# A change to a kernel

A Trainium2 kernel in raw Bass. Each change is traced through the code before it is run; then its result is given, and at the end why.

## The inputs

From the reference program:

~~~python
kernel_name = 'mk_prb_d1_jaxref_r8_21e11b'
~~~

The reference program's inputs, by name, type and shape:

~~~text
L0_attn_x: float32 [8, 512, 128]
L0_attn_Wq: float32 [128, 128]
L0_attn_Wk: float32 [128, 128]
L0_attn_Wv: float32 [128, 128]
L0_attn_Wb: float32 [16, 128]
L0_attn_bb: float32 [16]
L0_attn_Wo: float32 [128, 128]
L0_attn_bo: float32 [128]
L0_attn_scale: float32 [128]
L0_ffn_g1: float32 [128]
L0_ffn_g2: float32 [128]
L0_ffn_wq: float32 [128, 1024]
L0_ffn_wk: float32 [128, 256]
L0_ffn_wv: float32 [128, 256]
L0_ffn_wo: float32 [1024, 128]
L0_ffn_router_w: float32 [128, 8]
L0_ffn_router_b: float32 [8]
L0_ffn_w1: float32 [8, 128, 256]
L0_ffn_w2: float32 [8, 128, 256]
L0_ffn_w3: float32 [8, 256, 128]
~~~

## The kernel

This version passes the check below. Parts that the changes do not touch are left out, as marked.

~~~python
import concourse.bass as bass
from concourse import mybir
from contextlib import ExitStack
F32 = mybir.dt.float32
F32R = mybir.dt.float32r
I32 = mybir.dt.int32
BF16 = mybir.dt.bfloat16
U32 = mybir.dt.uint32
ALU = mybir.AluOpType
ACT = mybir.ActivationFunctionType
AX = mybir.AxisListType
B, T, D = 8, 512, 128
P = 128
NT = T // P
LH, LD = 16, 8
HQ, HKV, HD = 16, 4, 64
G = HQ // HKV
E, HID = 8, 256
CAP = (B * T) // 8
SG = 4
NS = -(-(B * NT + E - 1) // SG) * SG
NG = NS // SG
EPS = 1e-6
LN_EPS = 1e-5
CONST = [("ident", P), ("mask_qk", P), ("upto", P), ("ones", P), ("pick_h", LH),
         ("pair_h", 64), ("iota", E), ("less", E), ("steps", B * NT), ("tiles", NS),
         ("cos_l", T), ("sin_l", T), ("cos_s", T), ("sin_s", T)]
COFF = {}
# ... lines 29 to 32 left out
NCONST = _at
ROWS = [("bb", LH), ("bo", D), ("scale", D), ("g2", D), ("router_b", E)]
ROFF = {}
# ... lines 36 to 39 left out
NROWS = _at
def body_steps():
    side = {n: [] for n in range(HQ)}
    def put(n, at, *steps):
        side[n] += [(at, st) for st in steps]
    def project(n, at, kind, rel, i):
        put(n, at, (kind, rel, i))
        put(n, at + 6, (kind + "R", rel, i))
        later, rel = (n + 1, rel) if n + 1 < HQ else (0, rel - 1)
        put(later, at + 2, (kind + "H", rel, i))
        put(later, at + 4, (kind + "L", rel, i))
# ... lines 51 to 80 left out
    put(9, 5, ("RB", -1, 0))
    put(11, 5, ("RC", -1, 0))
    put(12, 3, ("R2", -1, 0))
    put(6, 7, ("LNA", 1, 0))
    put(7, 5, ("LN", 1, 0))
# ... lines 86 to 98 left out
    put(1, 7, ("LB", 0, 0))
    put(2, 3, ("LP", 0, 3), ("LE", 0, 0))
    put(2, 7, ("LA", 0, 1))
    put(3, 1, ("EE", 0, 1))
    put(3, 7, ("LE", 0, 1))
    for e in range(LD):
        put(4 + e, 1, ("LK", 0, e))
# ... lines 106 to 118 left out
    for n in range(HQ):
        m, r = (n + 2, 0) if n + 2 < HQ else (n + 2 - HQ, 1)
        e, q = (n + 1, 0) if n + 1 < HQ else (0, 1)
        main = [[("M", r, (m, 0)), ("X", q, (e, NT - 1))], [("S", 0, (n, 0))],
                [("M", r, (m, 1)), ("X", r, (m, 0)), ("D", q, e)], [("S", 0, (n, 1))],
                [("M", r, (m, 2)), ("X", r, (m, 1))], [("S", 0, (n, 2))],
                [("M", r, (m, 3)), ("X", r, (m, 2))], []]
        if n % 2 == 0:
            main[7].append(("V", 0, n // 2 - 1) if n else ("V", -1, HQ // 2 - 1))
        for at, group in enumerate(main):
            steps += [x for a, x in side[n] if a == at]
# ... lines 130 to 132 left out
SIDE_DVE = ("V", "Q", "K", "XN", "BL", "LP", "ZD", "CN", "LY", "LG", "PC", "RK")
SIDE_ACT = ("XG", "VP", "LV", "LB", "ZR", "XF", "RR")
COUNTED = {
    "fill": SIDE_DVE + SIDE_ACT, "ed": SIDE_DVE, "ea": SIDE_ACT, "sc": ("M",), "mx": ("M",),
    "exp": ("X",), "rden": ("D",), "wr": ("D",), "tr": ("S",), "p": ("S",), "wo": ("WO",),
    "hi": ("XN", "XH", "QH", "KH"), "xl": ("XL",), "rot": ("QR", "KR"), "low": ("QL", "KL"),
    "var": ("LN", "LM", "H1S", "LYS"), "rstd": ("LN", "LM", "H1S", "LYS"), "norm": ("LNR", "LMR"),
    "xf": ("H1R",), "res": ("XR",), "elu": ("EE",), "eluexp": ("EE",), "lphi": ("LE",), "zbe": ("BX",),
    "beta": ("BE",), "wide": ("LR", "ZB"), "kv": ("LK",), "scan": ("LS", "ZS"), "seen": ("LO", "ZO"), "la": ("LYR",),
    "oh": ("G3",), "share": ("RK",), "top": ("LG",), "dif": ("DX",), "dexp": ("DX",), "pick": ("P3",), "rk": ("R2",),
}
class Order:
    def __init__(self):
        full = body_steps()
        self.steps, self.at, self.total = {}, {}, {}
# ... lines 148 to 158 left out
    def base(self, b, body, name):
        t = {k: v[name] for k, v in self.total.items()}
        if body == -1:
            return 0
        if body == 0:
            return t[-1]
        if body == 1:
            return b * t[1] + (t[-1] + t[0] - t[1])
        done = t[-1] + t[0] + (B - 2) * t[1]
        return done if body == B - 1 else done + t[B - 1]
    def value(self, b, body, name, kind, rel, i):
        own = self.at[body].get((name, kind, rel, i))
        if own is not None:
            return self.base(b, body, name) + own
        before = {0: (-1,), 1: (0, 1), B - 1: (1,), B: (B - 1,), -1: ()}[body]
        back = [self.total[q][name] - self.at[q][name, kind, rel + 1, i] for q in before
                if (name, kind, rel + 1, i) in self.at[q]]
        if not back:
            return None
        assert len(back) == len(before), (name, kind, rel, i)
        return self.base(b, body, name) - min(back)
    def last(self, body, name, steps):
        b = 2 if body == 1 else body
        counts = [(self.value(b, body, name, *st), st) for st in steps if st is not None and st[0] in COUNTED[name]]
        counts = [c for c in counts if c[0] is not None]
        return max(counts, key=lambda c: c[0])[1] if counts else None
    def ring(self, b, body):
        fills = {k: [st for st in self.steps[k] if st[0] in SIDE_DVE + SIDE_ACT] for k in self.steps}
        before = {0: -1, 1: 1, B - 1: 1, B: B - 1}.get(body)
        if body == 1 and b == 1:
            before = 0
        start = self.base(b, body, "fill") % 2
        lead = [(k, r - 1, i) for k, r, i in fills[before][-2:]] if before is not None else [None, None]
        both = lead + fills[body]
        return {st: ((start + n) % 2, both[n]) for n, st in enumerate(fills[body])}
def attention_kernel(nc, x, w_lin, w_lout, w_att, w_out, w_up, w_down, w_router, g1, rows, consts, out):
    ctx = ExitStack()
    with ctx:
        def sb(name, shape, dt=F32):
            return ctx.enter_context(nc.sbuf_tensor(name, shape, dt))
        def sem(name):
            return ctx.enter_context(nc.semaphore(name))
# ... lines 201 to 206 left out
        def const(name):
            a, w = COFF[name]
            return c_all[:, a:a + w]
        def row(name):
            a, w = ROFF[name]
            return rows_sb[:, a:a + w]
        cb = sb("cb", [P, 2 * P], BF16)
        ident_b, mask_qk_b = cb[:, 0:P], cb[:, P:2 * P]
        NW = HQ * HD + HKV * HD + HKV * HD
# ... lines 216 to 231 left out
        seen = lin_area[:, :].rearrange("p (e t) -> p e t", e=LD)
        rot = sb("rot", [P, 2, T])
        r_a = sb("r_a", [P, 2, T])
        r_m = sb("r_m", [P, 2, T])
        r_sin = sb("r_sin", [P, 2, T])
        r_swap = sb("r_swap", [P, 2, T])
        row_h = sb("row_h", [P, 2, T], F32R)
        row_l = sb("row_l", [P, 2, T], F32R)
        qk_l = sb("qk_l", [P, 2, T])
        ql, kl = qk_l[:, 0, :], qk_l[:, 1, :]
# ... lines 242 to 252 left out
        NQ = 8
# ... lines 254 to 256 left out
        NPT = P * (NT * (NT + 1) // 2)
        NH = 4
# ... lines 259 to 304 left out
        sorted_x = nc.dram_tensor("sorted_x", (NS * P, D), F32).ap()
        sorted_y = nc.dram_tensor("sorted_y", (NS * P, D), F32).ap()
        tokens_x = nc.dram_tensor("tokens_x", (B, P, NT * D), F32).ap()
        v_rows = nc.dram_tensor("v_rows", (P, T), F32).ap()
        partial = nc.dram_tensor("partial", (B, P, NT * D), F32).ap()
        bank = [ctx.enter_context(nc.psum_tensor(f"bank{i}", [P, 512], F32)) for i in range(8)]
# ... lines 311 to 318 left out
        s_ea = sem("s_ea")
# ... lines 320 to 322 left out
        s_res = sem("s_res")
        s_hi = sem("s_hi")
        s_xl = sem("s_xl")
        s_rot = sem("s_rot")
        s_swap = [sem("s_swap0"), sem("s_swap1")]
        s_row = [sem("s_row0"), sem("s_row1")]
        s_low = sem("s_low")
        s_zbe = sem("s_zbe")
        s_beta = sem("s_beta")
        s_elu = sem("s_elu")
        s_eluexp = sem("s_eluexp")
        s_lphi = sem("s_lphi")
        s_vst = sem("s_vst")
        s_vrep = sem("s_vrep")
        s_wide = sem("s_wide")
        s_kv = sem("s_kv")
        s_scan = sem("s_scan")
# ... lines 340 to 393 left out
        NLOAD, NLATE = 5, 3
        order = Order()
        WQ, WK, WV = 0, 1024, 1280
        POFF = [sum(T - P * i for i in range(j)) for j in range(NT)]
        QOFF = [sum(P * (i + 1) for i in range(qt)) for qt in range(NT)]
        PIECES = [[0], [1], [2, 3]]
        PROJ = ["Q0", "K0", "Q1", "Q2", "Q3", "Q4", "K1", "Q5", "Q6", "Q7"]
        ROWS_DMA = {"Q": 4, "K": 8}
        score_bank, turn_bank, wo_bank, side_bank = bank[0:3], bank[3:5], bank[5], bank[6:8]
        def bcast(ap, n):
            return ap.unsqueeze(2).to_broadcast([ap.shape[0], ap.shape[1], n])
        def tile(ap, n):
            return ap[:, n * P:(n + 1) * P]
        def when(eng, semaphore, value):
            if value is not None:
                eng.wait_ge(semaphore, value)
        def before(step, n, per_batch):
            k = step - n
            return (0, k) if k >= 0 else (-1, k + per_batch)
        def scored(b, rel, n, qt):
            return (((b + rel) * HQ + n) * NT + qt) % 3
        def turn_of(kind, i):
            return PROJ.index(f"{kind}{i}") % 2
        def swapped(b, rel, kind, i):
            k = PROJ.index(f"{kind}{i}")
            return s_swap[k % 2], 64 * ((b + rel) * len(PROJ) // 2 + k // 2 + 1)
        def in_rows(b, rel, kind, i, earlier=0):
            k = PROJ.index(f"{kind}{i}") - earlier
            per_batch = sum(ROWS_DMA[name[0]] for name in PROJ[k % 2::2])
            done = sum(ROWS_DMA[name[0]] for name in PROJ[k % 2:k + 1:2]) if k >= 0 else 0
            return s_row[k % 2], 16 * ((b + rel) * per_batch + done)
        def run_bodies(eng, body):
            body(-1, -1)
            body(0, 0)
            for b in range(1, B - 1):
                body(b, 1)
            body(B - 1, B - 1)
            body(B, B)
        @block.sync
        def _(sp):
# ... lines 434 to 443 left out
            def body(b, which):
                def at(name, kind, rel, i):
                    return order.value(b, which, name, kind, rel, i)
                for kind, rel, i in order.steps[which]:
# ... lines 448 to 452 left out
                    elif kind in ("Q", "K"):
                        sp.wait_ge(s_ed, at("ed", kind, rel, i))
                        r = turn_of(kind, i)
                        done, _ = swapped(b, rel, kind, i)
                        for to in range(0, P, HD // 2):
                            of = to ^ (HD // 2)
                            sp.dma_start(r_swap[to:to + HD // 2, r, :], r_sin[of:of + HD // 2, r, :]).then_inc(done, 16)
                    elif kind == "QL":
                        sp.wait_ge(s_low, at("low", kind, rel, i))
                        r = turn_of("Q", i)
                        done, _ = in_rows(b, rel, "Q", i)
                        a, o = 2 * i % NQ, (2 * i + 1) % NQ
                        sp.dma_start(qs[0:HD, a, :].bitcast(F32), row_h[0:HD, r, :].bitcast(F32)).then_inc(done, 16)
                        sp.dma_start(qs[HD:P, a, :].bitcast(F32), row_l[0:HD, r, :].bitcast(F32)).then_inc(done, 16)
                        sp.dma_start(qs[0:HD, o, :].bitcast(F32), row_l[HD:P, r, :].bitcast(F32)).then_inc(done, 16)
                        sp.dma_start(qs[HD:P, o, :].bitcast(F32), row_h[HD:P, r, :].bitcast(F32)).then_inc(done, 16)
                    elif kind == "KL":
                        sp.wait_ge(s_low, at("low", kind, rel, i))
                        r = turn_of("K", i)
                        done, _ = in_rows(b, rel, "K", i)
                        for a in range(2):
                            for to in (0, HD):
                                of = slice(a * HD, (a + 1) * HD)
                                sp.dma_start(kh[to:to + HD, 2 * i + a, :].bitcast(F32), row_h[of, r, :].bitcast(F32)).then_inc(done, 16)
                                sp.dma_start(klo[to:to + HD, 2 * i + a, :].bitcast(F32), row_l[of, r, :].bitcast(F32)).then_inc(done, 16)
                    elif kind == "LG":
                        sp.wait_ge(s_xf, at("xf", "H1R", rel, 0))
                        sp.dma_start(tokens_x[b - 1], xf[:, :, :].rearrange("p n d -> p (n d)")).then_inc(s_xfst, 16)
                    elif kind == "R2":
                        sp.wait_ge(s_rk, at("rk", "R2", rel, 0))
                        sp.dma_start(partial[b - 1], ob[:, :, :].rearrange("p n d -> p (n d)")).then_inc(s_out, 16)
                    elif kind == "LYR" and b + 2 < B:
# ... lines 485 to 495 left out
            sp.nop().then_inc(s_ysfree, 1)
            sp.wait_ge(s_scat, 16 * B * NT)
            sp.dma_start(xs, sxv[0]).then_inc(s_xs, 16)
            sp.wait_ge(s_xst, 1)
            sp.dma_start(xs, sxv[1]).then_inc(s_xs, 16)
            with sp.Fori(1, NG - 1) as i:
                sp.wait_ge(s_xst, i + 1)
                sp.dma_start(xs, sxv[i + 1]).then_inc(s_xs, 16)
                sp.wait_ge(s_ys, i)
                sp.dma_start(syv[i - 1], ys[:, :, :]).then_inc(s_yst, 16)
                sp.wait_ge(s_yst, 16 * i)
                sp.nop().then_inc(s_ysfree, 1)
            for i in (NG - 1, NG):
                sp.wait_ge(s_ys, i)
                sp.dma_start(syv[i - 1], ys[:, :, :]).then_inc(s_yst, 16)
                if i < NG:
                    sp.wait_ge(s_yst, 16 * i)
                    sp.nop().then_inc(s_ysfree, 1)
            sp.wait_ge(s_out, 16 * B)
            sp.dma_start(ob[:, :, :].rearrange("p n d -> p (n d)"), partial[0]).then_inc(s_pin, 16)
            with sp.Fori(1, B) as i:
                sp.wait_ge(s_fin, i)
                sp.dma_start(ov[i - 1], ob[:, :, :]).then_inc(s_done, 16)
                sp.wait_ge(s_done, 16 * i)
                sp.dma_start(ob[:, :, :].rearrange("p n d -> p (n d)"), partial[i]).then_inc(s_pin, 16)
            sp.wait_ge(s_fin, B)
            sp.dma_start(ov[B - 1], ob[:, :, :]).then_inc(s_done, 16)
            sp.wait_ge(s_done, 16 * B)
        ROOTS = {"LN": (2, 3), "LM": (4, 5), "H1S": (6, 7), "LYS": (8, 9)}
        @block.gpsimd
        def _(pool):
            nc.gpsimd.memset(half[:, :], -0.5).then_inc(s_half, 1)
            pool.wait_ge(s_half, 1)
            nc.gpsimd.memset(ob_zero[:, :], 0.0).then_inc(s_half, 1)
            pool.wait_ge(s_half, 2)
            for i in range(NS // SG):
                pool.dma_start(sxv[i].rearrange("p k d -> p k d"),
                               ob_zero[:, :].unsqueeze(1).to_broadcast([P, SG, D])).then_inc(s_zero, 16)
            pool_own = [(s_half, 2)]
            def body(b, which):
                def at(name, kind, rel, i):
                    return order.value(b, which, name, kind, rel, i)
                own = pool_own[0]
                for kind, rel, i in order.steps[which]:
                    if kind in ("QR", "KR"):
                        when(pool, *own)
                        own = (s_rot, at("rot", kind, rel, i))
                        pool.wait_ge(s_ed, at("ed", kind[0], rel, i))
                        pool.wait_ge(*swapped(b, rel, kind[0], i))
                        r = turn_of(kind[0], i)
                        nc.gpsimd.tensor_tensor(rot[:, r, :], rot[:, r, :], r_swap[:, r, :], ALU.add).then_inc(s_rot, 1)
                    if kind == "D":
                        pool.wait_ge(s_rden, at("rden", kind, rel, i))
                        pair, a = i // 2, i % 2
                        r, k = before(pair, 1, HQ // 2)
                        when(pool, s_fill, at("fill", "RR", rel + r, k))
                        nc.gpsimd.tensor_copy(rden_q[:, :, a, :],
                                              rden[:, i % NH, :].unsqueeze(2).to_broadcast([P, NT, HD])).then_inc(s_wr, 1)
                    if kind in ("LR", "ZB"):
                        when(pool, *own)
                        own = (s_wide, at("wide", kind, rel, i))
                        if kind == "LR":
                            pool.wait_ge(s_beta, at("beta", "BE", rel, 0))
                            when(pool, s_fill, at("fill", "ZR", rel - 1, 0))
                        else:
                            pool.wait_ge(s_ed, at("ed", "ZD", rel, 0))
                            pool.wait_ge(s_fill, at("fill", "LB", rel, 0))
                        if kind == "LR":
                            dst = wide[:, :, :].rearrange("p n (h d) -> p n h d", h=LH)
                            part = zb[:, 0].unsqueeze(3).to_broadcast([P, NT, LH, LD])
                        else:
                            dst = wide[:, :, :].rearrange("p n (d h) -> p n d h", h=LH)
                            part = rden_l[:, :, :].unsqueeze(2).to_broadcast([P, NT, LD, LH])
                        nc.gpsimd.tensor_copy(dst, part).then_inc(s_wide, 1)
                    if kind == "LK":
                        pool.wait_ge(s_vrep, 16 * (b + 1))
                        pool.wait_ge(s_lphi, at("lphi", "LE", rel, 1))
                        nc.gpsimd.tensor_tensor(seen[:, i, :], seen[:, i, :], kl, ALU.mult).then_inc(s_kv, 1)
                    if kind in ("LO", "ZO"):
                        pool.wait_ge(s_scan, at("scan", {"LO": "LS", "ZO": "ZS"}[kind], rel, i))
                        mine = seen[:, i, :] if kind == "LO" else z_w
                        nc.gpsimd.tensor_tensor(mine, mine, ql, ALU.mult).then_inc(s_seen, 1)
                    if kind in ROOTS:
                        when(pool, *own)
                        own = (s_rstd, at("rstd", kind, rel, i))
                        pool.wait_ge(s_var, at("var", kind, rel, i))
                        a, o = ROOTS[kind]
                        nc.gpsimd.tensor_tensor(st[:, o, :], st[:, a, :], half[:, :], ALU.pow).then_inc(s_rstd, 1)
                pool_own[0] = own
            run_bodies(pool, body)
            pool.wait_ge(s_zero, 16 * (NS // SG))
            pool.wait_ge(s_slot, 1)
            pool.wait_ge(s_xfl, 16)
            for t in range(B * NT):
                pool.indirect_dma_start(sorted_x[:, :], bass.IndirectOffsetOnAxis(ap=slot[:, t:t + 1], axis=0),
                                        xf_all[:, t, :], None).then_inc(s_scat, 16)
            pool.wait_ge(s_yst, 16 * (NS // SG))
            for i in range(B):
                if i >= 2:
                    pool.wait_ge(s_fin, i - 1)
                for n in range(NT):
                    t = i * NT + n
                    pool.indirect_dma_start(yg[i % 2][:, n, :], None, sorted_y[:, :],
                                            bass.IndirectOffsetOnAxis(ap=slot[:, t:t + 1], axis=0))\
                        .then_inc(s_yg[i % 2], 16)
        @block.tensor
        def _(pe):
            pe.wait_ge(s_load, 16 * NLOAD)
            def split_product(out_, lh, ll, rh, rl):
                nc.tensor.matmul(out_, lh, rh, start=True, stop=False)
                nc.tensor.matmul(out_, lh, rl, start=False, stop=False)
                return nc.tensor.matmul(out_, ll, rh, start=False, stop=True)
            def body(b, which):
                ring = order.ring(b, which)
                def at(name, kind, rel, i):
                    return order.value(b, which, name, kind, rel, i)
                for kind, rel, i in order.steps[which]:
# ... lines 613 to 627 left out
                    if kind == "M":
                        n, qt = i
                        r, k = before(n * NT + qt, 3, HQ * NT)
                        when(pe, s_exp, at("exp", "X", rel + r, (k // NT, k % NT)))
                        if qt == 0:
                            pe.wait_ge(*in_rows(b, rel, "Q", n // 2))
# ... lines 634 to 639 left out
                    elif kind == "S":
# ... lines 641 to 643 left out
                        r, k = before(n * 3 + piece, 2, HQ * 3)
                        when(pe, s_p, at("p", "S", rel + r, (k // 3, k % 3)))
                        js = PIECES[piece]
                        bk = turn_bank[(n * 3 + piece) % 2]
# ... lines 648 to 665 left out
                    elif kind == "WO":
                        pe.wait_ge(s_ed, at("ed", "V", rel, i))
                        if i == 0:
                            when(pe, s_xf, at("xf", "H1R", rel - 1, 0))
                        for qt in range(NT):
                            last = nc.tensor.matmul(tile(wo_bank, qt), tile(oT[:, i % 2, :], qt), wout[:, i, :],
# ... lines 672 to 765 left out
            def turn_tokens(i):
                pe.wait_ge(s_xs, 16 * i + 16)
                for k in range(SG):
                    last = nc.tensor.transpose(tile(bank[0], k), xs[:, k, :], const("ident"))
                last.then_inc(s_xst, 1)
            def factors(i):
                pe.wait_ge(s_xstc, i + 1)
                for k in range(SG):
                    e = pe.value_load(expert[0:1, bass.ds(i * SG + k, 1)], min_val=0, max_val=E - 1)
                    nc.tensor.matmul(bank[1 + k][:, :], xsT[:, k, :],
                                     wup[:, bass.ds(e, 1), :].rearrange("p e n -> p (e n)"),
                                     start=True, stop=True).then_inc(s_eup, 1)
            def turn_hidden(i):
                for k in range(SG):
                    pe.wait_ge(s_ehg, i * SG + k + 1)
                    for c in range(2):
                        last = nc.tensor.transpose(bank[5 + k // 2][:, (k % 2) * HID + c * P:(k % 2) * HID + (c + 1) * P],
                                                   ehg[:, k, c * P:(c + 1) * P], const("ident"))
                    if k % 2 == 1:
                        last.then_inc(s_eht, 1)
            def outputs(i):
                for k in range(SG):
                    e = pe.value_load(expert[0:1, bass.ds(i * SG + k, 1)], min_val=0, max_val=E - 1)
                    pe.wait_ge(s_ehtc, i * 2 + k // 2 + 1)
                    for c in range(2):
                        o = (k % 2) * HID + c * P
                        last = nc.tensor.matmul(tile(bank[7], k), eht[k // 2][:, o:o + P],
                                                wdown[:, bass.ds(e, 1), c, :].rearrange("p e n -> p (e n)"),
                                                start=(c == 0), stop=(c == 1))
                last.then_inc(s_ey, 1)
# ... lines 796 to 806 left out
        def _(act):
# ... lines 808 to 811 left out
            def body(b, which):
                ring = order.ring(b, which)
                def at(name, kind, rel, i):
                    return order.value(b, which, name, kind, rel, i)
                def empty(dst, src, step):
                    act.wait_ge(s_fill, at("fill", *step))
                    nc.scalar.activation(dst, src, ACT.Copy).then_inc(s_ea, 1)
                for step in order.steps[which]:
                    kind, rel, i = step
                    bk = side_bank[ring[step][0]] if step in ring else None
                    if kind == "RR":
                        r, k = before(i, 1, HQ // 2)
                        when(act, s_ed, at("ed", "V", rel + r, k))
                        empty(rden_t[:, :], bk[:, :], step)
                    elif kind == "X":
                        n, qt = i
                        if qt == 0:
                            r, k = before(n, NH, HQ)
                            when(act, s_tr, at("tr", "S", rel + r, (k, 2)))
                        act.wait_ge(s_mx, at("mx", "M", rel, i))
                        w = (qt + 1) * P
# ... lines 833 to 835 left out
                    elif kind == "S":
                        n, piece = i
                        if piece == 0:
                            r, k = before(n, NH, HQ)
                            when(act, s_fill, at("fill", "V", rel + r, k // 2))
                        act.wait_ge(s_tr, at("tr", *step))
                        js = PIECES[piece]
# ... lines 843 to 849 left out
                    elif kind == "LB":
                        when(act, s_scan, at("scan", "LS", rel - 1, LD - 1))
                        empty(beta_w[:, :], bk[:, :], step)
                    elif kind == "ZR":
# ... lines 854 to 857 left out
                    elif kind == "XN":
                        act.wait_ge(s_fill, at("fill", *step))
                        nc.scalar.activation(xn_h[:, :], bk[:, :], ACT.Copy).then_inc(s_hi, 1)
                    elif kind == "XH":
                        act.wait_ge(s_ea, at("ea", "XG", rel, 0))
                        nc.scalar.activation(xg_h[:, :], xgt[:, :], ACT.Copy).then_inc(s_hi, 1)
                    elif kind == "LW":
                        act.wait_ge(s_vst, 16 * (b + 1))
                        when(act, s_fill, at("fill", "CN", rel - 1, 0))
                        act.dma_start(lin_area[:, :], v_rows.rearrange("(h e) t -> h (e t)", e=LD)
                                      .unsqueeze(1).to_broadcast([LH, LD, LD * T])).then_inc(s_vrep, 16)
                    elif kind in ("QH", "KH"):
                        act.wait_ge(s_rot, at("rot", kind[0] + "R", rel, i))
                        free, value = in_rows(b, rel, kind[0], i, earlier=2)
                        if value > 0:
                            act.wait_ge(free, value)
                        r = turn_of(kind[0], i)
                        nc.scalar.activation(row_h[:, r, :], rot[:, r, :], ACT.Copy).then_inc(s_hi, 1)
                    elif kind == "XG":
                        act.wait_ge(s_fill, at("fill", *step))
                        nc.scalar.activation(xgt[:, :], bk[:, :], ACT.Copy, scale=g1_sb[:, :]).then_inc(s_ea, 1)
                    elif kind == "XR":
                        when(act, s_var, at("var", "H1S", -1, 0))
                        act.wait_ge(s_norm, at("norm", "LNR", rel, 0))
                        nc.scalar.activation(xres[:, :, :], xn[:, :, :], ACT.Copy).then_inc(s_res, 1)
# ... lines 883 to 893 left out
            def tokens(i):
                act.wait_ge(s_xst, i + 1)
                nc.scalar.activation(xsT[:, :, :], bank[0][:, :].rearrange("p (k t) -> p k t", k=SG), ACT.Copy)\
                    .then_inc(s_xstc, 1)
            def gelus(i):
                for k in range(SG):
                    act.wait_ge(s_eup, i * SG + k + 1)
                    nc.scalar.activation(ehc[:, k, :], bank[1 + k][:, 0:HID], ACT.Copy).then_inc(s_ehc, 1)
                for k in range(SG):
                    act.wait_ge(s_ehp, i * SG + k + 1)
                    nc.scalar.activation(ehg[:, k, :], ehp[:, k, :], ACT.Gelu).then_inc(s_ehg, 1)
            def keep_outputs(i):
                act.wait_ge(s_ey, i + 1)
                act.wait_ge(s_ysfree, i + 1)
                nc.scalar.activation(ys[:, :, :], bank[7][:, :].rearrange("p (k d) -> p k d", k=SG), ACT.Copy)\
                    .then_inc(s_ys, 1)
# ... lines 910 to 917 left out
        def _(dve):
            v = nc.vector
            links = [0]
            def setup(ins):
                links[0] += 1
                ins.then_inc(s_setup, 1)
                dve.wait_ge(s_setup, links[0])
# ... lines 925 to 928 left out
            def body(b, which):
                ring = order.ring(b, which)
                def at(name, kind, rel, i):
                    return order.value(b, which, name, kind, rel, i)
                def link(ins):
                    chained[0] += 1
                    ins.then_inc(s_chain, 1)
                    dve.wait_ge(s_chain, chained[0])
                def filled(step):
                    dve.wait_ge(s_fill, at("fill", *step))
                def emptied(ins, step):
                    ins.then_inc(s_ed, 1)
                    dve.wait_ge(s_ed, at("ed", *step))
                def mean_square(src, step, eps):
                    link(v.tensor_tensor(sq[:, :, :], src, src, ALU.mult))
                    link(v.tensor_reduce(st[:, 0, :], sq[:, :, :], AX.X, ALU.add))
                    v.tensor_scalar(st[:, ROOTS[step[0]][0], :], st[:, 0, :], 1.0 / D, eps, ALU.mult, ALU.add)\
                        .then_inc(s_var, 1)
                    return s_var, at("var", *step)
                def root(of, rel, i):
                    dve.wait_ge(s_rstd, at("rstd", of, rel, i))
                    return bcast(st[:, ROOTS[of][1], :], D)
                own = last_own[0]
                for step in order.steps[which]:
                    kind, rel, i = step
                    bk = side_bank[ring[step][0]] if step in ring else None
                    if kind == "M":
                        n, qt = i
                        dve.wait_ge(s_sc, at("sc", *step))
                        v.tensor_reduce(negm[:, n % NH, qt:qt + 1], score_bank[scored(b, rel, n, qt)][:, 0:(qt + 1) * P],
                                        AX.X, ALU.max, negate=True).then_inc(s_mx, 1)
                        continue
                    if kind == "D":
                        dve.wait_ge(s_exp, at("exp", "X", rel, (i, NT - 1)))
                        v.reciprocal(rden[:, i % NH, :], den[:, i % NH, :]).then_inc(s_rden, 1)
                        continue
                    if kind == "V":
                        r, k = before(i, 2, HQ // 2)
                        when(dve, s_wo, at("wo", "WO", rel + r, k))
                        dve.wait_ge(s_ea, at("ea", "RR", rel, i))
                        filled(step)
                        v.tensor_tensor(oT[:, i % 2, :], bk[:, :], rden_t[:, :], ALU.mult).then_inc(s_ed, 1)
                        continue
                    if kind in ("LS", "ZS"):
                        dve.wait_ge(s_ea, at("ea", "LB", rel, 0))
                        if kind == "LS":
                            dve.wait_ge(s_kv, at("kv", "LK", rel, i))
                        mine = seen[:, i, :] if kind == "LS" else z_w
                        v.tensor_tensor_scan(mine, beta_w[:, :], seen[:, i, :] if kind == "LS" else kl, 0.0,
                                             ALU.mult, ALU.add).then_inc(s_scan, 1)
                        continue
                    if kind in ("LNA", "LN", "LNR", "LM", "LMR", "XN", "XL", "BL", "BE", "LP", "LA", "LE", "ZD", "CN", "LY", "LYS",
                                "LYM", "LYR", "H1", "H1S", "H1R", "LG", "G2", "G3", "PC", "P2", "P3", "RA", "RK", "RB",
                                "RC", "R2", "Q", "QL", "K", "KL"):
                        dve.wait_ge(*own)
                    if kind == "LNA":
                        x_b = xt[:, (b + rel) % 2]
                        dve.wait_ge(s_x[(b + rel) % 2], 16 * ((b + rel) // 2 + 1))
                        when(dve, s_res, at("res", "XR", rel - 1, 0))
                        when(dve, s_fill, at("fill", "XN", rel - 1, 0))
                        link(v.tensor_reduce(st[:, 0, :], x_b, AX.X, ALU.add))
                        link(v.tensor_scalar(st[:, 1, :], st[:, 0, :], 1.0 / D, None, ALU.mult))
                        link(v.tensor_tensor(xn[:, :, :], x_b, bcast(st[:, 1, :], D), ALU.subtract))
                        own = (s_chain, chained[0])
                    elif kind == "LN":
                        own = mean_square(xn[:, :, :], step, LN_EPS)
                    elif kind == "LNR":
                        v.tensor_tensor(xn[:, :, :], xn[:, :, :], root("LN", rel, i), ALU.mult).then_inc(s_norm, 1)
                        own = (s_norm, at("norm", *step))
                    elif kind == "LM":
                        link(v.tensor_tensor(st[:, 1, :], st[:, 3, :], st[:, 3, :], ALU.mult))
                        link(v.scalar_tensor_tensor(st[:, 1, :], st[:, 0, :], 1.0 / D, st[:, 1, :], ALU.mult, ALU.mult))
                        v.tensor_scalar(st[:, 4, :], st[:, 1, :], 1.0, EPS, ALU.mult, ALU.add).then_inc(s_var, 1)
                        own = (s_var, at("var", *step))
                    elif kind == "LMR":
                        if which == -1:
                            dve.wait_ge(s_load, 16 * NLOAD)
                            v.tensor_copy(cb[:, :], c_all[:, 0:2 * P])
                            dve.wait_ge(s_wsplit, 1)
                            v.scalar_tensor_tensor(watt_l[:, 0:HQ * HD], watt[:, 0:HQ * HD], HD ** -0.5,
                                                   watt_h[:, 0:HQ * HD], ALU.mult, ALU.subtract)
                            v.tensor_tensor(watt_l[:, HQ * HD:], watt[:, HQ * HD:], watt_h[:, HQ * HD:], ALU.subtract)
                            v.tensor_tensor(wlin_l[:, :], wlin[:, :], wlin_h[:, :], ALU.subtract).then_inc(s_const, 1)
                        v.tensor_tensor(xg[:, :, :], xn[:, :, :], root("LM", rel, i), ALU.mult).then_inc(s_norm, 1)
                        own = (s_norm, at("norm", *step))
                    elif kind == "XN":
                        filled(step)
                        dve.wait_ge(s_hi, at("hi", *step))
                        v.tensor_tensor(xn_l[:, :], bk[:, :], xn_h[:, :], ALU.subtract).then_inc(s_ed, 1)
                        own = (s_ed, at("ed", *step))
                    elif kind == "XL":
                        dve.wait_ge(s_hi, at("hi", "XH", rel, 0))
                        v.tensor_tensor(xg_l[:, :], xgt[:, :], xg_h[:, :], ALU.subtract).then_inc(s_xl, 1)
                        own = (s_xl, at("xl", *step))
                    elif kind == "BL":
                        filled(step)
                        v.tensor_tensor(zb[:, 0], bk[:, 0:NT * LH].rearrange("p (n h) -> p n h", n=NT),
                                        row("bb").unsqueeze(1).to_broadcast([P, NT, LH]), ALU.add).then_inc(s_ed, 1)
                        own = (s_ed, at("ed", *step))
                    elif kind == "BE":
                        dve.wait_ge(s_zbe, at("zbe", "BX", rel, 0))
                        link(v.tensor_scalar(zb[:, 2], zb[:, 1], 1.0, None, ALU.add))
                        link(v.reciprocal(zb[:, 3], zb[:, 2]))
                        when(dve, s_wide, at("wide", "LR", rel - 1, 0))
                        v.tensor_scalar(zb[:, 0], zb[:, 3], 0.8, 0.999, ALU.max, ALU.min).then_inc(s_beta, 1)
                        own = (s_beta, at("beta", *step))
                    elif kind == "LP":
                        filled(step)
                        k = i // 2
                        if i % 2 == 0:
                            v.tensor_tensor(r_a[:, k, :], bk[:, :], const("cos_l"), ALU.mult).then_inc(s_ed, 1)
                            own = (s_ed, at("ed", *step))
                        else:
                            if k == 1:
                                dve.wait_ge(s_vst, 16 * (b + 1))
                            v.tensor_tensor(r_m[:, k, :], bk[:, :], const("sin_l"), ALU.mult).then_inc(s_ed, 1)
                            own = (s_ed, at("ed", *step))
                    elif kind == "LA":
                        link(v.tensor_tensor(r_a[:, i, :], r_a[:, i, :], r_m[:, i, :], ALU.add))
                        v.tensor_scalar(r_m[:, i, :], r_a[:, i, :], 0.0, None, ALU.min).then_inc(s_elu, 1)
                        own = (s_elu, at("elu", "EE", rel, i))
                    elif kind == "LE":
                        dve.wait_ge(s_eluexp, at("eluexp", "EE", rel, i))
                        v.scalar_tensor_tensor(qk_l[:, i, :], r_a[:, i, :], 0.0, r_m[:, i, :], ALU.max, ALU.add)\
                            .then_inc(s_lphi, 1)
                        own = (s_lphi, at("lphi", *step))
                    elif kind == "ZD":
                        filled(step)
                        when(dve, s_wide, at("wide", "ZB", rel - 1, 0))
                        link(v.tensor_scalar(rden_l[:, :, :], bk[:, 0:NT * LH].rearrange("p (n h) -> p n h", n=NT), EPS,
                                             None, ALU.add))
                        v.reciprocal(rden_l[:, :, :], rden_l[:, :, :]).then_inc(s_ed, 1)
                        own = (s_ed, at("ed", *step))
                    elif kind == "CN":
                        filled(step)
                        dve.wait_ge(s_ea, at("ea", "ZR", rel, 0))
                        v.tensor_tensor(atT[:, :], bk[:, :], rden_w, ALU.mult).then_inc(s_ed, 1)
                        own = (s_ed, at("ed", *step))
                    elif kind == "LY":
                        filled(step)
                        dve.wait_ge(s_res, at("res", "XR", rel, 0))
                        emptied(v.tensor_tensor(yl[:, :, :], xres[:, :, :], bk[:, :].rearrange("p (n d) -> p n d", n=NT),
                                                ALU.add), step)
                        link(v.tensor_tensor(yl[:, :, :], yl[:, :, :],
                                             row("bo").unsqueeze(1).to_broadcast([P, NT, D]), ALU.add))
                        own = (s_chain, chained[0])
                    elif kind == "LYS":
                        own = mean_square(yl[:, :, :], step, EPS)
                    elif kind == "LYM":
                        link(v.tensor_tensor(yl[:, :, :], yl[:, :, :], root("LYS", rel, i), ALU.mult))
                        link(v.tensor_tensor(yl[:, :, :], yl[:, :, :],
                                             row("scale").unsqueeze(1).to_broadcast([P, NT, D]), ALU.mult))
                        own = (s_chain, chained[0])
                    elif kind == "LYR":
                        v.tensor_tensor(yl[:, :, :], yl[:, :, :], xt[:, (b + rel) % 2], ALU.add).then_inc(s_la, 1)
                        own = (s_la, at("la", *step))
                    elif kind == "H1":
                        dve.wait_ge(s_wo, at("wo", "WO", rel, HQ // 2 - 1))
                        link(v.tensor_tensor(h1[:, :, :], xres[:, :, :],
                                             wo_bank[:, :].rearrange("p (n d) -> p n d", n=NT), ALU.add))
                        own = (s_chain, chained[0])
                    elif kind == "H1S":
                        own = mean_square(h1[:, :, :], step, EPS)
                    elif kind == "H1R":
                        link(v.tensor_tensor(xf[:, :, :], h1[:, :, :], root("H1S", rel, i), ALU.mult))
                        v.tensor_tensor(xf[:, :, :], xf[:, :, :], row("g2").unsqueeze(1).to_broadcast([P, NT, D]),
                                        ALU.mult).then_inc(s_xf, 1)
                        own = (s_xf, at("xf", *step))
                    elif kind in ("Q", "K"):
                        filled(step)
                        r = turn_of(kind, i)
                        turn, name = before(PROJ.index(f"{kind}{i}"), 2, len(PROJ))
                        name = PROJ[name]
                        when(dve, s_rot, at("rot", name[0] + "R", rel + turn, int(name[1])))
                        v.tensor_tensor(rot[:, r, :], bk[:, :], const("cos_s"), ALU.mult)
                        v.tensor_tensor(r_sin[:, r, :], bk[:, :], const("sin_s"), ALU.mult)\
                            .then_inc(s_ed, 1)
                        own = (s_ed, at("ed", *step))
                    elif kind in ("QL", "KL"):
                        dve.wait_ge(s_hi, at("hi", kind[0] + "H", rel, i))
                        r = turn_of(kind[0], i)
                        v.tensor_tensor(row_l[:, r, :], rot[:, r, :], row_h[:, r, :], ALU.subtract).then_inc(s_low, 1)
                        own = (s_low, at("low", *step))
                    elif kind == "LG":
                        filled(step)
                        emptied(v.tensor_tensor(lg[:, 0], bk[:, 0:NT * E].rearrange("p (n e) -> p n e", n=NT),
                                                row("router_b").unsqueeze(1).to_broadcast([P, NT, E]), ALU.add), step)
                    if kind in ("LG", "G2"):
                        less = const("less").unsqueeze(1).to_broadcast([P, NT, E])
                        for k in (0,) if kind == "LG" else (1,):
                            link(v.tensor_reduce(mx[:, k, :], lg[:, k], AX.X, ALU.max))
                            link(v.tensor_tensor(eq[:, :, :], lg[:, k], bcast(mx[:, k, :], E), ALU.is_equal))
                            link(v.tensor_tensor(eq[:, :, :], eq[:, :, :], less, ALU.mult))
                            link(v.tensor_reduce(mi[:, :], eq[:, :, :], AX.X, ALU.min))
                            link(v.tensor_tensor(oh[:, :, k, :], less, bcast(mi[:, :], E), ALU.is_equal))
                            if k == 0:
                                v.scalar_tensor_tensor(lg[:, 1], oh[:, :, 0, :], -3.0e38, lg[:, 0], ALU.mult,
                                                       ALU.add).then_inc(s_top, 1)
                                own = (s_top, at("top", *step))
                    if kind == "G2":
                        own = (s_chain, chained[0])
                    elif kind == "G3":
                        v.tensor_copy(ohc[:, 0], carry[:, :, :])
                        link(v.tensor_tensor(ohc[:, 1], carry[:, :, :], oh[:, 0], ALU.add))
                        for n in range(2, NT):
                            link(v.tensor_tensor(ohc[:, n], ohc[:, n - 1], oh[:, n - 1], ALU.add))
                        v.tensor_tensor(carry[:, :, :], ohc[:, NT - 1], oh[:, NT - 1], ALU.add).then_inc(s_oh, 1)
                        v.tensor_tensor(tk[:, 0, :, 0], mx[:, 1, :], mx[:, 0, :], ALU.subtract).then_inc(s_dif, 1)
                        own = (s_dif, at("dif", "DX", rel, 0))
                    if kind == "PC":
                        filled(step)
                        cnt = bk[:, 0:NT * 2 * E].rearrange("p (n k e) -> p n k e", n=NT, k=2)
                        link(v.tensor_copy(pos[:, :, 0, :], cnt[:, :, 0, :]))
                        v.tensor_tensor(pos[:, :, 1, :], cnt[:, :, 1, :], pos[:, :, 0, :], ALU.add).then_inc(s_ed, 1)
                        own = (s_ed, at("ed", *step))
                    elif kind == "P2":
                        link(v.scalar_tensor_tensor(em[:, :, :, :].rearrange("p n k e -> p (n k e)"),
                                                    pos[:, :, :, :].rearrange("p n k e -> p (n k e)"), float(CAP),
                                                    oh[:, :, :, :].rearrange("p n k e -> p (n k e)"), ALU.is_lt, ALU.mult))
                        fit = tk[:, 1]
                        link(v.tensor_reduce(fit, em[:, :, :, :], AX.X, ALU.add))
                        iota = const("iota").unsqueeze(1).to_broadcast([P, NT, E])
                        for k in range(2):
                            last = v.tensor_tensor(emi[:, :, k, :], em[:, :, k, :], iota, ALU.mult)
                        link(last)
                        link(v.tensor_reduce(tk[:, 2], emi[:, :, :, :], AX.X, ALU.add))
                        link(v.tensor_tensor(tk[:, 3, :, 0], tk[:, 2, :, 0], tk[:, 2, :, 1], ALU.max))
# ... lines 1156 to 1166 left out
                    elif kind == "RA":
# ... lines 1168 to 1172 left out
                        link(v.tensor_tensor(tk[:, 7], tk[:, 6], fit, ALU.mult))
                        link(v.tensor_tensor(tk[:, 8], tk[:, 6], tk[:, 7], ALU.subtract))
                        v.tensor_tensor(tk[:, 9, :, 0], tk[:, 7, :, 0], tk[:, 7, :, 1], ALU.add)
                        link(v.tensor_tensor(tk[:, 9, :, 1], tk[:, 8, :, 0], tk[:, 8, :, 1], ALU.add))
# ... lines 1177 to 1185 left out
                    elif kind == "RB":
                        dve.wait_ge(s_xfst, 16 * b)
                        link(v.tensor_tensor(xf[:, :, :], xf[:, :, :], tk[:, 9, :, 1:2].to_broadcast([P, NT, D]), ALU.mult))
                        own = (s_chain, chained[0])
                    elif kind == "RC":
                        link(v.tensor_tensor(h1[:, :, :], xf[:, :, :], h1[:, :, :], ALU.add))
                        own = (s_chain, chained[0])
                    elif kind == "R2":
                        if b > 1:
                            dve.wait_ge(s_out, 16 * (b - 1))
# ... lines 1196 to 1209 left out
            step(v.tensor_tensor_scan(total[:, 2], const("ones")[:, 0:E], total[:, 1], 0.0, ALU.mult, ALU.add))
            step(v.tensor_tensor(total[:, 3], total[:, 2], total[:, 1], ALU.subtract))
            step(v.tensor_scalar(total[:, 3], total[:, 3], float(P), -1.0, ALU.mult, ALU.add))
            c3 = cmp[:, 0:E * B * NT].rearrange("p (t e) -> p t e", e=E)
# ... lines 1214 to 1222 left out
            def products(i):
                for k in range(SG):
                    dve.wait_ge(s_ehc, i * SG + k + 1)
                    v.tensor_tensor(ehp[:, k, :], bank[1 + k][:, HID:2 * HID], ehc[:, k, :], ALU.mult).then_inc(s_ehp, 1)
            def turned_hidden(i):
                for k in range(SG // 2):
                    dve.wait_ge(s_eht, i * 2 + k + 1)
                    v.tensor_copy(eht[k], bank[5 + k][:, :]).then_inc(s_ehtc, 1)
# ... lines 1231 to 1241 left out
def _rope(width, t):
    import numpy as np
    inv = (1.0 / (np.float32(10000.0) ** (np.arange(0, width, 2, dtype=np.float32) / np.float32(width))))
    ang = np.arange(t, dtype=np.float32)[:, None] * inv.astype(np.float32)[None, :]
    ang = np.concatenate([ang, ang], axis=1)
    sign = np.concatenate([-np.ones(width // 2), np.ones(width // 2)]).astype(np.float32)
    cos, sin = np.cos(ang), np.sin(ang) * sign
    return np.tile(cos.T, (P // width, 1)), np.tile(sin.T, (P // width, 1))
def constants():
# ... lines 1251 to 1260 left out
    c["iota"] = np.tile(np.arange(E), (P, 1))
    c["less"] = c["iota"] - E
    c["steps"] = np.tile(np.arange(B * NT) * P, (P, 1))
    c["tiles"] = np.tile(np.arange(NS), (P, 1))
# ... lines 1265 to 1268 left out
def kernel(**inputs):
# ... lines 1270 to 1273 left out
    def exchanged(w, width):
        w = w.reshape(w.shape[0], -1, 2, width // 2)
        return w[:, :, ::-1, :].reshape(w.shape[0], -1)
# ... lines 1277 to 1284 left out
    arrays = {
        "x": g["L0_attn_x"], "w_lin": w_lin, "w_lout": w_lout, "w_att": w_att, "w_out": w_out,
        "w_up": w_up, "w_down": g["L0_ffn_w3"], "w_router": g["L0_ffn_router_w"],
        "g1": g["L0_ffn_g1"].reshape(D, 1), "rows": np.tile(rows[None, :], (P, 1)), "consts": constants(),
# ... lines 1289 to 1291 left out
    args = [nc.dram_tensor(k, v.shape, mybir.dt.from_np(v.dtype), kind="ExternalInput").ap() for k, v in arrays.items()]
    args.append(nc.dram_tensor("out", (B, T, D), F32, kind="ExternalOutput").ap())
# ... lines 1294 to 1296 left out
~~~

## The check

Each version is built for the chip and then run in the instruction-level simulator with its race detector on. The run must end, and the outputs must be finite and agree with the reference within bounds. A version can fail by a data race, a semaphore race, a deadlock, NaN or inf, wrong values, a read of memory that it has not written, or a refusal by the build. The simulator fills memory that was never written with NaN and refuses most reads of bytes that still belong to an earlier tile.

## Change 1, to the kernel above

~~~diff
--- before.py
+++ after.py
@@ -537,6 +537,10 @@
                     return order.value(b, which, name, kind, rel, i)
                 own = pool_own[0]
                 for kind, rel, i in order.steps[which]:
+                    if kind in ("QL", "KL"):
+                        pool.wait_ge(s_hi, at("hi", kind[0] + "H", rel, i))
+                        r = turn_of(kind[0], i)
+                        nc.gpsimd.tensor_tensor(row_l[:, r, :], rot[:, r, :], row_h[:, r, :], ALU.subtract).then_inc(s_low, 1)
                     if kind in ("QR", "KR"):
                         when(pool, *own)
                         own = (s_rot, at("rot", kind, rel, i))
@@ -973,13 +977,15 @@
                         dve.wait_ge(s_ea, at("ea", "LB", rel, 0))
                         if kind == "LS":
                             dve.wait_ge(s_kv, at("kv", "LK", rel, i))
+                        else:
+                            dve.wait_ge(s_lphi, at("lphi", "LE", rel, 1))
                         mine = seen[:, i, :] if kind == "LS" else z_w
                         v.tensor_tensor_scan(mine, beta_w[:, :], seen[:, i, :] if kind == "LS" else kl, 0.0,
                                              ALU.mult, ALU.add).then_inc(s_scan, 1)
                         continue
                     if kind in ("LNA", "LN", "LNR", "LM", "LMR", "XN", "XL", "BL", "BE", "LP", "LA", "LE", "ZD", "CN", "LY", "LYS",
                                 "LYM", "LYR", "H1", "H1S", "H1R", "LG", "G2", "G3", "PC", "P2", "P3", "RA", "RK", "RB",
-                                "RC", "R2", "Q", "QL", "K", "KL"):
+                                "RC", "R2", "Q", "K"):
                         dve.wait_ge(*own)
                     if kind == "LNA":
                         x_b = xt[:, (b + rel) % 2]
@@ -1099,16 +1105,11 @@
                         r = turn_of(kind, i)
                         turn, name = before(PROJ.index(f"{kind}{i}"), 2, len(PROJ))
                         name = PROJ[name]
-                        when(dve, s_rot, at("rot", name[0] + "R", rel + turn, int(name[1])))
+                        when(dve, s_low, at("low", name[0] + "L", rel + turn, int(name[1])))
                         v.tensor_tensor(rot[:, r, :], bk[:, :], const("cos_s"), ALU.mult)
                         v.tensor_tensor(r_sin[:, r, :], bk[:, :], const("sin_s"), ALU.mult)\
                             .then_inc(s_ed, 1)
                         own = (s_ed, at("ed", *step))
-                    elif kind in ("QL", "KL"):
-                        dve.wait_ge(s_hi, at("hi", kind[0] + "H", rel, i))
-                        r = turn_of(kind[0], i)
-                        v.tensor_tensor(row_l[:, r, :], rot[:, r, :], row_h[:, r, :], ALU.subtract).then_inc(s_low, 1)
-                        own = (s_low, at("low", *step))
                     elif kind == "LG":
                         filled(step)
                         emptied(v.tensor_tensor(lg[:, 0], bk[:, 0:NT * E].rearrange("p (n e) -> p n e", n=NT),
~~~

### Trace

1. Hunks in order.
   - Pool body gains a QL/KL branch: wait `s_hi`, subtract `rot[:, r]` − `row_h[:, r]` into `row_l[:, r]`, increment `s_low`. Pool `own` is not touched.
   - DVE `ZS` gains `dve.wait_ge(s_lphi, at("lphi", "LE", rel, 1))`.
   - The DVE own-wait list loses QL and KL.
   - DVE Q/K waits on `s_low` of the projection two back, where it waited on `s_rot`.
   - The DVE QL/KL branch goes, with its `s_hi` wait and its `own = (s_low, ...)`.

2. Inputs of the moved subtraction. `row_h[:, r]` is written by ACT in QH/KH, `.then_inc(s_hi, 1)`. The Pool waits for exactly that count, `at("hi", kind[0] + "H", rel, i)`. All `s_hi` increments (XN, XH, QH, KH) come from ACT, whose queue is strict FIFO, so the count identifies the instruction. `rot[:, r]` was last written by Pool QR. Is the Pool read of its own earlier write ordered? The Trainium skill's GPSIMD page warns that consecutive Pool instructions are no barrier between the cores. Here the path is QR → `s_rot` → `act.wait_ge(s_rot, at("rot", kind[0] + "R", rel, i))` → QH → `s_hi` → Pool, a real semaphore chain. Both inputs are complete.

3. Output `row_l[:, r]`, write after read. The SP DMAs of projection k−2 read the same slot. ACT QH waits `in_rows(b, rel, kind[0], i, earlier=2)` before it writes `row_h`. For Q1 (k=2, r=0) this is Q0's four DMAs: 16·((b+rel)·per_batch + 4) on `s_row[0]`. The even projections are Q0, Q1, Q3, K1, Q6: 4+4+4+8+4 = 24 per batch. For Q0, k = −2, done is 0, and the value is 16·24·(b+rel): all of the earlier batches' DMAs on that slot. At batch 0 the value is 0 and nothing earlier exists. Since the Pool waits for QH, those DMAs have landed before `row_l` is overwritten. The earlier QL write on that slot precedes those DMAs. No hazard on `row_l`.

4. `s_low` as a counter. COUNTED has `"low": ("QL", "KL")`. One increment per step, now all from Pool instead of all from DVE. SP still waits `at("low", kind, rel, i)` before its four or eight DMAs. No step increments it twice, because the DVE branch is removed. The first visible wait on `s_low` by another engine is the new DVE one. A mixed-source count does not arise.

5. DVE Q/K overwriting `rot[:, r]`, `r_sin[:, r]`. Readers of the old contents: Pool QL (new), ACT QH, Pool QR, the swap DMAs. Take Q3 (index 4): `before(4, 2, 10)` gives (0, 2), name Q1, wait on `low` QL 1. `s_low` of Q1 follows Pool's read of `rot`; by step 2 it also follows QH, then QR, then `pool.wait_ge(*swapped(...))`, so the DMAs reading `r_sin` are done. For Q0, `before(0, 2, 10)` gives (−1, 8): Q6 of the preceding batch. For K0 it is Q7. `r_swap[:, r]` is rewritten by SP only after `s_ed` of Q, so its old reader QR is ordered too. The replaced wait is weaker than the new one; nothing is lost.

6. Does the new wait resolve, and can it cycle? Is QL(k−2) before Q(k) in the step list? The `project` lines put L at position +4 of the head after Q. The placements themselves are among the left-out lines. In the version that passes, DVE reads `rot` in QL and overwrites it in Q(k) in its own program order, with the same slot r, so QL(k−2) must stand before Q(k) or its values would be destroyed. The wait therefore points backwards. `value` finds the step in the current body, or through `back` in the earlier bodies; `when` skips None. The `len(back) == len(before)` assertion is the same lookup used for `rot`, and a spilled L carries rel−1 in the next body, consistent with `rel + turn` there. Part of `Order.__init__` is left out, so the filtering of end bodies is not visible.

7. Deadlock on the Pool queue. Pool QL waits on ACT QH, two positions earlier in the step list; QH waits on QR (earlier) and on DMAs gated by `s_low` two projections earlier. Pool, ACT, SP and DVE walk `order.steps[which]` in one order, and each printed wait on this loop refers to earlier steps. Pool D, LR, LK and the roots behind QL merely start later. A closed cycle would need a wait on a later step, and none appears.

8. What the removed DVE `dve.wait_ge(*own)` at QL supplied. Steps M, D, V, LS and ZS skip the own-wait.
   - M: `negm` slot reuse is covered through `s_sc`, whose PE step waited for `s_exp` three tiles earlier.
   - D: reads `den` after `s_exp`; the reuse of `rden` goes through V of that earlier pair, `dve.wait_ge(s_ea, at("ea", "RR", rel, i))`, with RR downstream of the Pool copy. The PE part of RR is left out.
   - V: waits on `s_wo`, `s_ea`, `s_fill`, none through QL.
   - LS: `s_kv` comes after `pool.wait_ge(s_lphi, at("lphi", "LE", rel, 1))`.
   - ZS: reads `kl = qk_l[:, 1, :]`, written by DVE LE with i=1. A same-engine read after write needs a semaphore, says the Trainium skill's VectorE page. The QL own-wait could have supplied it; the added `s_lphi` wait does now.
   
   ZS also writes `z_w`, whose definition is left out; the LE wait covers LE's reads too if it overlaps a DVE buffer used there.

9. The own chain itself. Before: X sets own, QL waits X, next waits `s_low`. Now the next listed step waits X directly. Each listed step still waits for the one before it. LA's `r_a` and `r_m`, and mean_square's `st`, remain covered.

10. What did the removed DVE wait on `s_hi` bring from ACT? Consumers have own waits: LE on `s_eluexp`, BE on `s_zbe`, LNA on `s_res`, XL on `s_hi` XH, CN on `s_ea`. Nothing printed hangs only on QL's wait.

11. Pool neighbours. `own` stays at the last QR, LR, ZB or root; QL writes only `row_l`, which no other Pool instruction touches. The next QR waits on its own `s_ed` for the slot, which follows `s_low`. LK and LO use `seen`, `kl`, `ql`, disjoint from `row_l`.

12. Operand legality. `rot`, `row_h`, `row_l` are SBUF, [128, 512], no PSUM operand. `row_l` and `row_h` are F32R, and printed Pool operations with known dtypes use F32. Could the builder refuse F32R on Pool, or round it otherwise? The Trainium skill does not say. ALU.subtract in a Pool `tensor_tensor` is ordinary elementwise work, and the DMAs read through `.bitcast(F32)`. This remains a small residual risk.

13. Forecast: the riskiest new access is Pool's late read of `rot[:, r]` against DVE's next Q/K write, closed by `when(dve, s_low, at("low", name[0] + "L", rel + turn, int(name[1])))`; the ZS read of `kl` is closed by its added wait. A pass is expected, with build refusal over F32R on Pool, or an ordering held only by left-out lines, as the remaining doubts.

Verdict before the run: it passes the check (chance of passing: 83 in 100).

### Result

The version passed the check. It also gave the right result on a Trainium2 chip.

## Why change 1 passed

A near version failed with a data race:

~~~text
RaceCondition: Single-core race (core 0)
READ(qk_l) without proper synchronization with prior op WRITE(qk_l) which is DVE instruction #77, but this READ is only synchronized with DVE instructions through #76.
Prior Instruction I-12899 : DVE TensorScalarPtr wait:S[s_eluexp]>=2 out=[dt.float32@qk_l_set+512:[[1024, 128], [1, 512]]] in=[dt.float32@r_a_set+512:[[1024, 128], [1, 512]], 0, dt.float32@r_m_set+512:[[1024, 128], [1, 512]]] op0=AluOpType.max reverse0=False op1=AluOpType.add reverse1=False apply_transpose=False is_tensor_scalar_addr=False is_scalar_tensor_tensor=True is_tensor_tensor_scan=False negate_second_output=False  update:S[s_lphi]++1
[cut]
~~~

From that version to this one:

~~~diff
--- before.py
+++ after.py
@@ -978,4 +978,6 @@
                         if kind == "LS":
                             dve.wait_ge(s_kv, at("kv", "LK", rel, i))
+                        else:
+                            dve.wait_ge(s_lphi, at("lphi", "LE", rel, 1))
                         mine = seen[:, i, :] if kind == "LS" else z_w
                         v.tensor_tensor_scan(mine, beta_w[:, :], seen[:, i, :] if kind == "LS" else kl, 0.0,
~~~

The easiest break is in `ZS`, which reads `kl`, that is `qk_l[:, 1, :]`, written on the same engine by `LE` with index 1. `ZS` ends in `continue` before `dve.wait_ge(*own)`, so it has no own-wait. Program order is not enough: the VectorE skill page says a same-engine read after write needs a semaphore.

In the starting kernel the wait most likely came from a `QL` or `KL` step on DVE, whose `dve.wait_ge(*own)` met the `s_lphi` count; the placement of `ZS` is in left-out lines. Moving those steps to Pool removes that wait, and `dve.wait_ge(s_lphi, at("lphi", "LE", rel, 1))` restores the order directly.

The near version lacks only that wait and its `else:`. Its message names the write, I-12899, with `wait:S[s_eluexp]>=2`, output `qk_l_set+512` and `s_lphi` increment, which is `LE` index 1. The read is synchronised only through DVE #76, while the write is #77. The printed part does not name the reader; it is likely the `ZS` scan, since the added wait cures it.

The moved subtraction is ordered too: Pool waits on `s_hi` before reading, and `when(dve, s_low, ...)` holds back DVE's next write of `rot[:, r]`.

The trace in hindsight. The forecast was right. Step 8 decided it: it listed the steps that skip the own-wait, found that `ZS` could have depended on the wait at `QL`, and closed it with the added `s_lphi` wait, as the near version's message confirms. Steps 2, 3 and 5 closed the moved reads and writes; the sum 4+4+4+8+4 = 24 and the predecessors Q1, Q6 and Q7 recount correctly. One sentence of step 4 is false: the new DVE wait is not the first visible wait on `s_low` by another engine, because SP already waits on it for `QL` and `KL`, as the same step says; the forecast did not rest on it. Step 12's doubt over F32R on Pool is settled for this instruction: the build accepted it and the chip's result was right. Steps 6, 7 and part of 8 rested on placements or definitions in left-out lines.

To carry over. When an instruction moves off VectorE, check what else the waits removed with it were ordering, especially for later VectorE steps that skip the common wait and read what an earlier VectorE step wrote.
